# Safe-score threshold of the first attention layer, and the ordering of the running-max path's row stores

A Trainium2 kernel in raw Bass, reviewed for correctness before it was run.

## The reference

~~~python
import numpy as np
import jax
import jax.numpy as jnp
def _softmax(x, axis=-1):
    return jax.nn.softmax(x, axis=axis)
def _gelu(x):
    return jax.nn.gelu(x, approximate=True)
def _silu(x):
    return jax.nn.silu(x)
def _sigmoid(x):
    return jax.nn.sigmoid(x)
def _layernorm(x, axis=-1, eps=1e-05):
    m = jnp.mean(x, axis=axis, keepdims=True)
    v = jnp.var(x, axis=axis, keepdims=True)
    return (x - m) / jnp.sqrt(v + eps)
def _scatter_add(tgt, idx, src, axis=0):
    return tgt.at[idx].add(src)
def _segment_sum(src, seg, n):
    return jax.ops.segment_sum(src, seg, n)
kernel_name = 'mk_adaln_d2_jaxref_r8_9ef1ff'
def setup_inputs(seed: int=0):
    np.random.seed(seed)
    _w = jnp.asarray
    def _L0_attn_setup():
        import jax, jax.numpy as jnp
        import numpy as np
        DIM = 128
        HEADS = 16
        DIM_HEAD = DIM // HEADS
        LATENT = DIM // 4
        SCALE = DIM_HEAD ** (-0.5)
        key = jax.random.key(seed)
        ks = jax.random.split(key, 8)
        B, S = (2, 256)
        init = lambda k, shape, fan_in: jax.random.normal(k, shape, jnp.float32) * fan_in ** (-0.5)
        return {'x': jax.random.normal(ks[0], (B, S, DIM), jnp.float32), 'Wq': init(ks[1], (DIM, DIM), DIM), 'bq': jnp.zeros((DIM,), jnp.float32), 'Wl': init(ks[2], (DIM, LATENT), DIM), 'bl': jnp.zeros((LATENT,), jnp.float32), 'Wk': init(ks[3], (LATENT, DIM), LATENT), 'bk': jnp.zeros((DIM,), jnp.float32), 'Wv': init(ks[4], (LATENT, DIM), LATENT), 'bv': jnp.zeros((DIM,), jnp.float32), 'Wo': init(ks[5], (DIM, DIM), DIM), 'bo': jnp.zeros((DIM,), jnp.float32)}
    _L0_attn_in = _L0_attn_setup()
    def _L0_ffn_setup():
        import jax, jax.numpy as jnp
        import numpy as np
        B, S, D, F, E, K = (4, 256, 128, 512, 8, 2)
        key = jax.random.key(seed)
        ks = jax.random.split(key, 8)
        x = jax.random.normal(ks[0], (B, S, D), dtype=jnp.float32)
        router_w = jax.random.normal(ks[1], (E, D), dtype=jnp.float32) * 0.02
        w1_w = jax.random.normal(ks[2], (E, F, D), dtype=jnp.float32) * 0.02
        w1_b = jax.random.normal(ks[3], (E, F), dtype=jnp.float32) * 0.02
        w2_w = jax.random.normal(ks[4], (E, D, F), dtype=jnp.float32) * 0.02
        w2_b = jax.random.normal(ks[5], (E, D), dtype=jnp.float32) * 0.02
        wg_w = jax.random.normal(ks[6], (E, F, D), dtype=jnp.float32) * 0.02
        wg_b = jax.random.normal(ks[7], (E, F), dtype=jnp.float32) * 0.02
        return {'x': x, 'router_w': router_w, 'w1_w': w1_w, 'w1_b': w1_b, 'w2_w': w2_w, 'w2_b': w2_b, 'wg_w': wg_w, 'wg_b': wg_b}
    _L0_ffn_in = _L0_ffn_setup()
    _L0_c = _w((lambda *s: np.random.randn(*s).astype(np.float32) * 0.05)(2, 128))
    _L0_wmod = _w((lambda *s: np.random.randn(*s).astype(np.float32) * 0.05)(128, 6 * 128) * 128 ** (-0.5))
    def _L1_attn_setup():
        import jax, jax.numpy as jnp
        import numpy as np
        NUM_HEADS = 16
        D_MODEL = 128
        HEAD_DIM = D_MODEL // NUM_HEADS
        EPS = 1e-06
        def _feature_map(x):
            return jax.nn.elu(x) + 1.0
        key = jax.random.key(seed)
        ks = jax.random.split(key, 9)
        B, S, D = (4, 1024, D_MODEL)
        scale = 1.0 / np.sqrt(D)
        inputs_q = jax.random.normal(ks[0], (B, S, D), dtype=jnp.float32)
        Wq = jax.random.normal(ks[1], (D, D), dtype=jnp.float32) * scale
        Wk = jax.random.normal(ks[2], (D, D), dtype=jnp.float32) * scale
        Wv = jax.random.normal(ks[3], (D, D), dtype=jnp.float32) * scale
        Wo = jax.random.normal(ks[4], (D, D), dtype=jnp.float32) * scale
        bq = jnp.zeros((D,), jnp.float32)
        bk = jnp.zeros((D,), jnp.float32)
        bv = jnp.zeros((D,), jnp.float32)
        bo = jnp.zeros((D,), jnp.float32)
        return {'inputs_q': inputs_q, 'Wq': Wq, 'bq': bq, 'Wk': Wk, 'bk': bk, 'Wv': Wv, 'bv': bv, 'Wo': Wo, 'bo': bo}
    _L1_attn_in = _L1_attn_setup()
    def _L1_ffn_setup():
        import jax, jax.numpy as jnp
        import numpy as np
        D_MODEL = 128
        N_EXPERTS = 8
        TOP_K = 2
        HIDDEN = 4 * D_MODEL
        key = jax.random.key(seed)
        ks = jax.random.split(key, 6)
        B, S = (2, 256)
        x = jax.random.normal(ks[0], (B, S, D_MODEL), dtype=jnp.float32)
        shared_w1 = jax.random.normal(ks[1], (HIDDEN, D_MODEL), dtype=jnp.float32) * 0.02
        shared_w2 = jax.random.normal(ks[2], (D_MODEL, HIDDEN), dtype=jnp.float32) * 0.02
        experts_w1 = jax.random.normal(ks[3], (N_EXPERTS, HIDDEN, D_MODEL), dtype=jnp.float32) * 0.02
        experts_w2 = jax.random.normal(ks[4], (N_EXPERTS, D_MODEL, HIDDEN), dtype=jnp.float32) * 0.02
        gate_w = jax.random.normal(ks[5], (N_EXPERTS, D_MODEL), dtype=jnp.float32) * 0.02
        return {'x': x, 'shared_w1': shared_w1, 'shared_w2': shared_w2, 'experts_w1': experts_w1, 'experts_w2': experts_w2, 'gate_w': gate_w}
    _L1_ffn_in = _L1_ffn_setup()
    _L1_c = _w((lambda *s: np.random.randn(*s).astype(np.float32) * 0.05)(2, 128))
    _L1_wmod = _w((lambda *s: np.random.randn(*s).astype(np.float32) * 0.05)(128, 6 * 128) * 128 ** (-0.5))
    _d = {'L0_attn_x': _L0_attn_in['x'], 'L0_attn_Wq': _L0_attn_in['Wq'], 'L0_attn_bq': _L0_attn_in['bq'], 'L0_attn_Wl': _L0_attn_in['Wl'], 'L0_attn_bl': _L0_attn_in['bl'], 'L0_attn_Wk': _L0_attn_in['Wk'], 'L0_attn_bk': _L0_attn_in['bk'], 'L0_attn_Wv': _L0_attn_in['Wv'], 'L0_attn_bv': _L0_attn_in['bv'], 'L0_attn_Wo': _L0_attn_in['Wo'], 'L0_attn_bo': _L0_attn_in['bo'], 'L0_ffn_router_w': _L0_ffn_in['router_w'], 'L0_ffn_w1_w': _L0_ffn_in['w1_w'], 'L0_ffn_w1_b': _L0_ffn_in['w1_b'], 'L0_ffn_w2_w': _L0_ffn_in['w2_w'], 'L0_ffn_w2_b': _L0_ffn_in['w2_b'], 'L0_ffn_wg_w': _L0_ffn_in['wg_w'], 'L0_ffn_wg_b': _L0_ffn_in['wg_b'], 'L0_c': _L0_c, 'L0_wmod': _L0_wmod, 'L1_attn_Wq': _L1_attn_in['Wq'], 'L1_attn_bq': _L1_attn_in['bq'], 'L1_attn_Wk': _L1_attn_in['Wk'], 'L1_attn_bk': _L1_attn_in['bk'], 'L1_attn_Wv': _L1_attn_in['Wv'], 'L1_attn_bv': _L1_attn_in['bv'], 'L1_attn_Wo': _L1_attn_in['Wo'], 'L1_attn_bo': _L1_attn_in['bo'], 'L1_ffn_shared_w1': _L1_ffn_in['shared_w1'], 'L1_ffn_shared_w2': _L1_ffn_in['shared_w2'], 'L1_ffn_experts_w1': _L1_ffn_in['experts_w1'], 'L1_ffn_experts_w2': _L1_ffn_in['experts_w2'], 'L1_ffn_gate_w': _L1_ffn_in['gate_w'], 'L1_c': _L1_c, 'L1_wmod': _L1_wmod}
    _x0 = _d['L0_attn_x']
    _d['L0_attn_x'] = jax.random.normal(jax.random.fold_in(jax.random.key(seed), 1), (2, 1024, 128), dtype=_x0.dtype)
    del _x0
    return _d
def reference(L0_attn_x, L0_attn_Wq, L0_attn_bq, L0_attn_Wl, L0_attn_bl, L0_attn_Wk, L0_attn_bk, L0_attn_Wv, L0_attn_bv, L0_attn_Wo, L0_attn_bo, L0_ffn_router_w, L0_ffn_w1_w, L0_ffn_w1_b, L0_ffn_w2_w, L0_ffn_w2_b, L0_ffn_wg_w, L0_ffn_wg_b, L0_c, L0_wmod, L1_attn_Wq, L1_attn_bq, L1_attn_Wk, L1_attn_bk, L1_attn_Wv, L1_attn_bv, L1_attn_Wo, L1_attn_bo, L1_ffn_shared_w1, L1_ffn_shared_w2, L1_ffn_experts_w1, L1_ffn_experts_w2, L1_ffn_gate_w, L1_c, L1_wmod):
    def _L0_attn_ref(x, Wq, bq, Wl, bl, Wk, bk, Wv, bv, Wo, bo):
        import jax, jax.numpy as jnp
        import numpy as np
        DIM = 128
        HEADS = 16
        DIM_HEAD = DIM // HEADS
        LATENT = DIM // 4
        SCALE = DIM_HEAD ** (-0.5)
        B, S, D = x.shape
        H, Dh = (HEADS, DIM_HEAD)
        q = (x @ Wq + bq).reshape(B, S, H, Dh)
        latent = x @ Wl + bl
        k = (latent @ Wk + bk).reshape(B, S, H, Dh)
        v = (latent @ Wv + bv).reshape(B, S, H, Dh)
        scores = jnp.einsum('bihd,bjhd->bhij', q, k) * SCALE
        attn = jax.nn.softmax(scores, axis=-1)
        out = jnp.einsum('bhij,bjhd->bihd', attn, v).reshape(B, S, D)
        out = out @ Wo + bo
        return out
    def _L0_ffn_ref(x, router_w, w1_w, w1_b, w2_w, w2_b, wg_w, wg_b):
        import jax, jax.numpy as jnp
        import numpy as np
        B, S, D, F, E, K = (4, 256, 128, 512, 8, 2)
        probs = jax.nn.softmax(jnp.einsum('bsd,ed->bse', x, router_w), axis=-1)
        token_probs, probs_idx = jax.lax.top_k(probs, K)
        gates = jnp.sum(token_probs[..., None] * jax.nn.one_hot(probs_idx, E, dtype=x.dtype), axis=-2)
        gates_e = jnp.moveaxis(gates, -1, 0)
        def body(acc, params):
            w1w, w1b, w2w, w2b, wgw, wgb, g = params
            y = jax.nn.gelu(jnp.einsum('bsd,fd->bsf', x, wgw) + wgb, approximate=False)
            h = y * (jnp.einsum('bsd,fd->bsf', x, w1w) + w1b)
            out = jnp.einsum('bsf,df->bsd', h, w2w) + w2b
            return (acc + out * g[..., None], None)
        acc0 = jnp.zeros_like(x)
        out, _ = jax.lax.scan(body, acc0, (w1_w, w1_b, w2_w, w2_b, wg_w, wg_b, gates_e))
        return out
    def _L1_attn_ref(inputs_q, Wq, bq, Wk, bk, Wv, bv, Wo, bo):
        import jax, jax.numpy as jnp
        import numpy as np
        NUM_HEADS = 16
        D_MODEL = 128
        HEAD_DIM = D_MODEL // NUM_HEADS
        EPS = 1e-06
        def _feature_map(x):
            return jax.nn.elu(x) + 1.0
        B, S, D = inputs_q.shape
        H, Dh = (NUM_HEADS, HEAD_DIM)
        q = (inputs_q @ Wq + bq).reshape(B, S, H, Dh)
        k = (inputs_q @ Wk + bk).reshape(B, S, H, Dh)
        v = (inputs_q @ Wv + bv).reshape(B, S, H, Dh)
        q = _feature_map(q)
        k = _feature_map(k)
        kv = jnp.einsum('bkhd,bkhm->bhdm', k, v)
        out = jnp.einsum('bqhd,bhdm->bqhm', q, kv)
        normalizer = jnp.einsum('bqhd,bkhd->bqh', q, k)
        normalizer = jnp.maximum(normalizer, EPS)
        out = out / normalizer[..., None]
        out = out.reshape(B, S, D)
        return out @ Wo + bo
    def _L1_ffn_ref(x, shared_w1, shared_w2, experts_w1, experts_w2, gate_w):
        import jax, jax.numpy as jnp
        import numpy as np
        D_MODEL = 128
        N_EXPERTS = 8
        TOP_K = 2
        HIDDEN = 4 * D_MODEL
        B, S, D = x.shape
        T = B * S
        x_flat = x.reshape(T, D)
        shared = jnp.einsum('td,dh->th', x_flat, shared_w1.T)
        shared = jnp.einsum('th,hd->td', jax.nn.silu(shared), shared_w2.T)
        gate_logits = x_flat @ gate_w.T
        top_k_gates, top_k_idx = jax.lax.top_k(gate_logits, TOP_K)
        top_k_gates = jax.nn.softmax(top_k_gates, axis=1)
        gates = jnp.zeros((T, N_EXPERTS), dtype=x.dtype)
        gates = gates.at[jnp.arange(T)[:, None], top_k_idx].set(top_k_gates)
        h = jnp.einsum('td,ehd->teh', x_flat, experts_w1)
        expert_out = jnp.einsum('teh,edh->ted', jax.nn.silu(h), experts_w2)
        selected = jnp.einsum('ted,te->td', expert_out, gates)
        return (shared + selected).reshape(B, S, D)
    x = L0_attn_x
    mod = (_silu(L0_c) @ L0_wmod).reshape(L0_c.shape[0], 6, 1, -1)
    sa, ca, ga, sb, cb, gb = (mod[:, 0], mod[:, 1], mod[:, 2], mod[:, 3], mod[:, 4], mod[:, 5])
    ga = (2 * (ga >= 0) - 1) * jnp.maximum(jnp.abs(ga), 0.25)
    gb = (2 * (gb >= 0) - 1) * jnp.maximum(jnp.abs(gb), 0.25)
    h = _layernorm(x, axis=-1) * (1 + ca) + sa
    x = x + ga * _L0_attn_ref(h, L0_attn_Wq, L0_attn_bq, L0_attn_Wl, L0_attn_bl, L0_attn_Wk, L0_attn_bk, L0_attn_Wv, L0_attn_bv, L0_attn_Wo, L0_attn_bo)
    h = _layernorm(x, axis=-1) * (1 + cb) + sb
    x = x + gb * _L0_ffn_ref(h, L0_ffn_router_w, L0_ffn_w1_w, L0_ffn_w1_b, L0_ffn_w2_w, L0_ffn_w2_b, L0_ffn_wg_w, L0_ffn_wg_b)
    mod = (_silu(L1_c) @ L1_wmod).reshape(L1_c.shape[0], 6, 1, -1)
    sa, ca, ga, sb, cb, gb = (mod[:, 0], mod[:, 1], mod[:, 2], mod[:, 3], mod[:, 4], mod[:, 5])
    ga = (2 * (ga >= 0) - 1) * jnp.maximum(jnp.abs(ga), 0.25)
    gb = (2 * (gb >= 0) - 1) * jnp.maximum(jnp.abs(gb), 0.25)
    h = _layernorm(x, axis=-1) * (1 + ca) + sa
    x = x + ga * _L1_attn_ref(h, L1_attn_Wq, L1_attn_bq, L1_attn_Wk, L1_attn_bk, L1_attn_Wv, L1_attn_bv, L1_attn_Wo, L1_attn_bo)
    h = _layernorm(x, axis=-1) * (1 + cb) + sb
    x = x + gb * _L1_ffn_ref(h, L1_ffn_shared_w1, L1_ffn_shared_w2, L1_ffn_experts_w1, L1_ffn_experts_w2, L1_ffn_gate_w)
    return x
_drawn_inputs = setup_inputs
def setup_inputs(seed=0):
    import zlib
    import numpy as np
    out = dict(_drawn_inputs(seed))
    spreads = {'L0_attn_bq': (0.0, 0.8),
     'L0_attn_bl': (0.0, 0.33),
     'L0_attn_bk': (0.0, 0.8),
     'L0_attn_bv': (0.0, 0.363),
     'L0_attn_bo': (0.0, 0.314),
     'L1_attn_bq': (0.0, 0.8),
     'L1_attn_bk': (0.0, 0.8),
     'L1_attn_bv': (0.0, 0.296),
     'L1_attn_bo': (0.0, 0.342)}
    factors = {'L0_ffn_router_w': 8.0,
     'L0_ffn_w1_w': 8.0,
     'L0_ffn_w1_b': 8.0,
     'L0_ffn_w2_w': 8.0,
     'L0_ffn_w2_b': 8.0,
     'L0_ffn_wg_w': 8.0,
     'L0_ffn_wg_b': 8.0,
     'L1_attn_Wq': 8.0,
     'L1_attn_Wk': 8.0,
     'L1_attn_Wv': 3.37,
     'L1_ffn_shared_w1': 4.168,
     'L1_ffn_shared_w2': 3.977,
     'L1_ffn_experts_w1': 6.174,
     'L1_ffn_experts_w2': 6.124,
     'L1_ffn_gate_w': 7.131}
    for name, (base, spread) in spreads.items():
        noise = np.random.default_rng([zlib.crc32(name.encode()), seed]).standard_normal(out[name].shape)
        drawn = base * np.exp(spread * noise) if base else spread * noise
        out[name] = jnp.asarray(drawn.astype(out[name].dtype))
    for name, factor in factors.items():
        out[name] = (out[name] * factor).astype(out[name].dtype)
    return out
~~~

## The kernel before

This version passed the check below.

Parts that the change does not touch are left out, as marked.

~~~python
from contextlib import ExitStack
import numpy as np
import concourse.bass as bass
from concourse import mybir
F32 = mybir.dt.float32
BF16 = mybir.dt.bfloat16
I32 = mybir.dt.int32
ALU = mybir.AluOpType
ACT = mybir.ActivationFunctionType
AX = mybir.AxisListType
P = 128
B, S = 2, 1024
T = B * S
NT = T // P
BT = S // P
HEADS, DH = 16, 8
HG = 4
GB = HEADS // HG
NG = B * GB
LAT = 32
E, FF = 8, 512
FC = FF // P
HALF = 512
NH = T // HALF
PIECES = 3
KR = PIECES * PIECES * DH
KM = KR + PIECES
KD = PIECES * DH
KX = (2 * PIECES - 1) * DH
SCALE = float(DH) ** -0.5
EPS_LN = 1e-5
EPS_NORM = 1e-6
BIG = 1e30
TOP = 2
MT = (TOP * T + E * (P - 1)) // P
RING = 3
AHEAD = 6
ROUND = 12
SAFE_SCORE = 60.0
C_ID, C_BLOCK, C_SEL, C_IOTA = 0, 128, 256, 384
C_HEAD = C_IOTA + NT * E
C_TRI = C_HEAD + HEADS
C_ONES = C_TRI + P
C_ROW = C_ONES + P
C_STEP = C_ROW + P
C_BEFORE = C_STEP + NT
C_PAIR = C_BEFORE + E * E
C_SPARE = C_PAIR + 2 * NT
C_PART = C_SPARE + MT
C_END = C_PART + 1
(V_BQ0, V_BK0, V_BL0, V_BQ1, V_CT) = (0, 1, 2, 3, 4)
V_EPS = V_CT + 2 * B
V_END = V_EPS + 1
R_BV0, R_BKV1, R_BO1 = 0, 128, 384
R_END = 512
(A_WQ0, A_WL0, A_RT0, A_WQ1, A_WKV1, A_WO1, A_RT1) = (0, 128, 160, 168, 296, 552, 680)
A_END = 688
W1_W = 2 * FF
def build(nc, x_in, consts_in, vecs_in, rows_in, attnw_in, lowrank_in, wo0_in, wmod_in, w2b_in, hb_in, up0_in,
          down0_in, shared1_in, exp1_in, out):
    q_scr = nc.dram_tensor("q_pieces", [NG, KD + PIECES, HG * S], BF16, kind="Internal").ap()
    k_scr = nc.dram_tensor("k_pieces", [NG, KX + PIECES, HG * S], BF16, kind="Internal").ap()
    hb_scr = nc.dram_tensor("hidden_bias_pieces", [PIECES, E * 2 * FF], BF16, kind="Internal").ap()
    h_scr = nc.dram_tensor("mixture_in", [T, P], F32, kind="Internal").ap()
    y_scr = [nc.dram_tensor(f"mixture_out{l}", [TOP * T + MT * P, P], F32, kind="Internal").ap() for l in range(2)]
    with ExitStack() as ctx:
        def sb(name, shape, dt=F32):
            return ctx.enter_context(nc.sbuf_tensor(name, shape, dt))
        def ps(name, shape):
            return ctx.enter_context(nc.psum_tensor(name, shape, F32))
        def sem(name):
            return ctx.enter_context(nc.semaphore(name))
        SAB = [ps("bank01", [P, 2 * HALF]), ps("bank23", [P, 2 * HALF])]
        B4, B5, B6, B7 = (ps(f"bank{i}", [P, HALF]) for i in (4, 5, 6, 7))
        consts = sb("consts", [P, C_END])
        ident = consts[:, C_ID:C_ID + P]
        block_mask = consts[:, C_BLOCK:C_BLOCK + P]
        den_sel = consts[:, C_SEL:C_SEL + P]
        iota = consts[:, C_IOTA:C_HEAD].rearrange("p (t e) -> p t e", e=E)
        vecs = sb("vecs", [P, V_END])
        rows = sb("rows", [P, R_END])
        attnw = sb("attnw", [P, A_END])
        lowrank = sb("lowrank", [LAT, 2 * P])
        wo0 = sb("wo0", [P, GB, P])
        wo0g = sb("wo0g", [P, B, GB, P])
        wo1g = sb("wo1g", [P, B, P])
        bo1g = sb("bo1g", [P, B, P])
        w2b = sb("w2b", [E, P])
        ones3 = sb("ones3", [PIECES, P], BF16)[:, :]
        silu_c = sb("silu_c", [P, 2 * B])
        modc = sb("modc", [P, 2, 6, B])
        gmod = sb("gmod", [P, 2, 4, B, P])
        norms = sb("norms", [HEADS, B, 2, 2])
        norm_s = sb("norm_s", [HEADS, 4])
        worst = sb("worst", [1, 2])
        need_max = sb("need_max", [1, 1], mybir.dt.int32)
        X = sb("X", [P, NT, P])
        hT = sb("hT", [P, T])
        XN = sb("XN", [P, B, BT, P])
        GT = sb("GT", [P, E, NT])
        stats = sb("stats", [P, BT, 6])
        mv = sb("mv", [P, BT, 2])
        sd = sb("sd", [P, BT])
        rstd = sb("rstd", [P, BT])
        latT = sb("latT", [LAT, S])
        R5 = sb("R5", [P, E * FF])
        V_all = R5[:, 0:NG * BT * HG * DH].rearrange("p (g i h d) -> p g i h d", g=NG, i=BT, h=HG)
        Vg = R5[:, E * FF // 2:E * FF].rearrange("p (n i h d) -> p n i h d", n=2, i=BT, h=HG)
        W0dn = R5[:, :].rearrange("p (e w) -> p e w", e=E)
        R3 = sb("R3", [P, E * 2 * FF])
        Kb = R3[:, 0:HG * S].bitcast(BF16).rearrange("p (n t) -> p n t", n=2)
        Qb = R3[:, HG * S:2 * HG * S].bitcast(BF16).rearrange("p (n t) -> p n t", n=2)
        W0up = R3[:, :].rearrange("p (e w) -> p e w", e=E)
        mx = sb("mx", [P, 2, HG * BT])
        mneg = sb("mneg", [HG * BT, P])
        m3 = sb("m3", [HG * BT, 2, PIECES, P], BF16)
        gate_w = sb("gate_w", [P, 12, NT, E])
        gate_s = sb("gate_s", [P, 10, NT])
        gsel = sb("gsel", [P, TOP, NT])
        seen = sb("seen", [P, NT + 1, E])
        exp_s = sb("exp_s", [P, 3, E])
        slot = sb("slot", [P, 4, TOP, NT])
        slot_i = sb("slot_i", [P, 3, TOP, NT], I32)
        dst = sb("dst", [P, 3, MT])
        dst_i = sb("dst_i", [P, MT], I32)
        tok_i = sb("tok_i", [P, MT], I32)
        tile_w = sb("tile_w", [1, MT, E])
        tile_e = sb("tile_e", [1, MT])
        tile_i = sb("tile_i", [1, MT], I32)
        Wsh = sb("Wsh", [P, W1_W])
        R1 = sb("R1", [P, 10240])
        ACC = R1[:, E * W1_W:E * W1_W + T].rearrange("p (i d) -> p i d", d=P)
        qk32 = R1[:, 0:4 * S].rearrange("p (b n t) -> p b n t", b=B, n=2)
        pieces = R1[:, 4 * S:10 * S].bitcast(BF16).rearrange("p (b n j t) -> p b n j t", b=B, n=2, j=PIECES)
        At = R1[:, 0:NG * S].rearrange("p (g t) -> p g t", g=NG)
        W1 = R1[:, 0:E * W1_W].rearrange("p (e w) -> p e w", e=E)
        R2 = sb("R2", [P, 8192])
        wmod = R2[:, 4096:4096 + 12 * P].rearrange("p (l w) -> p l w", l=2)
        silu_cb = R2[:, 4096 + 12 * P:4096 + (12 + 2 * B) * P].rearrange("p (n d) -> p n d", d=P)
        PR = R2[:, :].rearrange("p (n h t) -> p n h t", n=4, h=HG)
        BR = R2[0:PIECES, 0:E * FF].bitcast(BF16).rearrange("p (e w) -> p e w", e=E)
        H = R2[:, 0:2 * FC * HALF].rearrange("p (n f t) -> p n f t", n=2, f=FC)
        is_lane = R2[:, 4096:6144].bitcast(BF16).rearrange("p (n m) -> p n m", m=P)
        is_tile = R2[:, 6144:6144 + TOP * NT * MT // 2].bitcast(BF16).rearrange("p (n j) -> p n j", j=MT)
        in_tile = R2[:, 6144 + TOP * NT * MT // 2:6144 + 3 * TOP * NT * MT // 2].bitcast(BF16)\
            .rearrange("p (n w j) -> p n w j", w=2, j=MT)
        Yt = R2[:, 4096:8192].rearrange("p (c i d) -> p c i d", c=TOP, i=NT)
        KVW = 2 * P + 4
        attn1 = []
        for R in (R3, R2):
            ZQ, TQ, QF = (R[:, i * S:(i + 1) * S] for i in range(3))
            TK, KF = (R[:, i * S:(i + 1) * S].rearrange("p (i d) -> p i d", i=BT) for i in (3, 4))
            KVt = R[:, 5 * S:5 * S + BT * KVW].rearrange("p (i d) -> p i d", i=BT)
            KVB = R[:, 5 * S + BT * KVW:5 * S + BT * KVW + P + HEADS]
            NRM = R[:, 3 * S:3 * S + BT * HEADS].rearrange("p (i h) -> p i h", h=HEADS)
            attn1.append((ZQ, TQ, QF, TK, KF, KVt, KVB, NRM))
        gate_scratch = gate_w[:, :, :, :].rearrange("p n t e -> p (n t e)")
        gsign = gate_scratch[:, 0:2 * 2 * B * P]
        R4 = sb("R4", [P, 2560])
        hb32 = R4[0:E, 0:2 * FF]
        hb_pieces = R4[0:E, 2 * FF:5 * FF].bitcast(BF16).rearrange("p (j w) -> p j w", j=PIECES)
        PV_sb = R4[:, 0:2 * HALF].rearrange("p (n t) -> p n t", n=2)
        den_r = R4[:, 2 * HALF:3 * HALF]
        XgT = R4[:, 0:RING * P].rearrange("p (n d) -> p n d", n=RING)
        Yg = R4[:, RING * P:2 * RING * P].rearrange("p (n d) -> p n d", n=RING)
        act_out, hid, hidT = (R2[:, 4096 + 2 * i * FF:4096 + 2 * (i + 1) * FF].rearrange("p (n w) -> p n w", n=2) for i in range(3))
        Xg = R2[:, 4096 + 6 * FF:4096 + 6 * FF + AHEAD * P].rearrange("p (n d) -> p n d", n=AHEAD)
        lat = [latT[:, :], gate_scratch[0:LAT, 0:S]]
        gT = latT[0:E, :]
        SQ = R2[:, 6144:8192].rearrange("p (n t) -> p n t", n=2)
        zero_one = R2[:, 0:4096].bitcast(BF16).rearrange("p (n t) -> p n t", n=2)
        s_vecs, s_wm, s_small, s_wts = (sem(n) for n in ("vecs_loaded", "wmod_loaded", "small_loaded", "wts_loaded"))
        s_x = [sem(f"x_loaded_{b}") for b in range(B)]
        s_w0d, s_w0u, s_w1, s_br = (sem(n) for n in ("down0_loaded", "up0_loaded", "experts1_loaded", "bias_rows_loaded"))
        s_wo0 = sem("wo0_loaded")
        s_hb, s_hbs = sem("bias_pieces_ready"), sem("bias_pieces_stored")
        s_xm, s_hst = sem("mixture_in_ready"), sem("mixture_in_stored")
        s_wsh = sem("shared_loaded")
        s_dve, s_act, s_pool = sem("dve_chain"), sem("act_chain"), sem("pool_chain")
        s_silu, s_scb, s_modmm, s_mod = sem("silu_c_ready"), sem("silu_cb_ready"), sem("mod_products"), sem("mod_ready")
        s_rowmm, s_row, s_rows = sem("mod_row_products"), sem("mod_rows_evacuated"), sem("mod_rows_ready")
        s_var, s_sd, s_xn, s_tr, s_ht = (sem(n) for n in ("var_ready", "sd_ready", "xn_ready", "xn_turned", "ht_ready"))
        s_lat, s_latsb, s_qmm, s_kmm, s_vmm = (sem(n) for n in ("lat_mm", "lat_ready", "q_mm", "k_mm", "v_mm"))
        s_qk, s_v, s_pc = sem("qk_evacuated"), sem("v_ready"), sem("pieces_ready")
        s_sq, s_nb, s_nr, s_nt, s_ntr, s_flag = (sem(n) for n in (
            "squares_ready", "norms_summed", "norms_taken", "norm_bound", "norm_bound_turned", "need_max_ready"))
        s_zo, s_scr = sem("zero_one_ready"), [sem(f"pieces_stored_{b}") for b in range(B)]
        s_scr2 = [sem("max_rows_even_stored"), sem("max_rows_odd_stored")]
        s_kq = [sem("kq_even_loaded"), sem("kq_odd_loaded")]
        s_kqx = [sem("first_max_rows_even_loaded"), sem("first_max_rows_odd_loaded")]
        s_mm, s_mred, s_mtr, s_mev, s_m3, s_m3c = (sem(n) for n in ("max_scores", "max_taken", "max_turned", "max_evac", "max_split", "max_split_chain"))
        s_kqm = [sem("max_kq_even_loaded"), sem("max_kq_odd_loaded")]
        s_vz, s_vg, s_ones = sem("vg_padding_ready"), sem("vg_ready"), sem("ones_ready")
        s_st, s_ex, s_pv, s_pve, s_den, s_denr, s_at = (sem(n) for n in (
            "scores_ready", "probs_ready", "pv_done", "pv_evacuated", "den_spread", "den_recip", "attn_normed"))
        s_wog, s_wo = sem("wo_scaled"), sem("wo_done")
        s_res = [sem(f"mixture_added_{b}") for b in range(B)]
        s_lg, s_gx, s_ge, s_gate, s_gtr, s_gts, s_b2 = (sem(n) for n in (
            "logits_ready", "gate_exp_in", "gate_exp_out", "gates_ready", "gates_turned", "gates_t_ready", "bias2_ready"))
        s_acc0 = sem("acc_started")
        s_gm, s_y, s_o, s_ac = (sem(n) for n in ("shared_up", "shared_silu", "shared_down", "shared_taken"))
        s_ch, s_cnt, s_oh, s_im, s_idx = (sem(n) for n in (
            "choices_ready", "pairs_counted", "slot_tables_ready", "slots_inverted", "indices_ready"))
        def both(name):
# ... lines 205 to 216 left out
        SMALL = 4
        WTS = 2
        GI = GB
        ATT_UNITS = 2 * BT
        block = ctx.enter_context(nc.Block())
        @block.sync
        def _(sp):
# ... lines 224 to 249 left out
            for b in range(B):
# ... lines 251 to 255 left out
                                     pieces[:, b, n, at % PIECES, :]).then_inc(s_scr[b], 16)
                sp.wait_ge(s_scr[b], 16 * (2 * (b == 0) + 3 * PIECES - 1))
                if b == 0:
                    for k in range(2):
                        load_products(slice(k, k + 1), k, s_kqm[k])
                        load_max_rows(slice(k, k + 1), k, s_kqx[k])
            sp.wait_ge(s_hb, 1)
            sp.dma_start(hb_scr.rearrange("j (e w) -> e j w", e=E), hb_pieces).then_inc(s_hbs, 16)
            for k in range(2):
                sp.wait_ge(s_kqm[k], 32 * PIECES)
                sp.wait_ge(s_kqx[k], 32)
            sp.wait_ge(s_flag, 1)
            flag = sp.value_load(need_max[0:1, 0:1], min_val=0, max_val=1)
            with sp.If(flag != 0):
                with sp.Fori(1, NG // 2) as i:
                    for k in range(2):
                        sp.wait_ge(s_mm, (i * 2 + (k - 1)) * (HG * BT))
                        load_products(bass.ds(i * 2 + k, 1), k, s_kqm[k])
                for k in range(2):
                    sp.wait_ge(s_scr2[k], 16 * (NG // 2 + 1))
                sp.wait_ge(s_mm, NG * HG * BT)
                for k in range(2):
                    load_products(slice(k, k + 1), k, s_kq[k])
                    load_max_rows(slice(k, k + 1), k, s_kq[k])
            with sp.If(flag == 0):
                for k in range(2):
                    sp.sem_inc(s_kq[k], 32 * (PIECES + 1))
            with sp.Fori(1, NG // 2) as i:
                for k in range(2):
                    sp.wait_ge(s_st, (i * 2 + (k - 1)) * (2 * ATT_UNITS))
                    load_products(bass.ds(i * 2 + k, 1), k, s_kq[k])
                    load_max_rows(bass.ds(i * 2 + k, 1), k, s_kq[k])
            sp.wait_ge(s_st, NG * 2 * ATT_UNITS)
            for e in range(0, E, 2):
                sp.dma_start(W0up[:, e:e + 2, :], up0_in[:, e:e + 2, :]).then_inc(s_w0u, 16)
            sp.wait_ge(s_pv, NG * ATT_UNITS + 4)
            sp.dma_start(W0dn, down0_in).then_inc(s_w0d, 16)
            sp.wait_ge(s_hbs, 16)
            sp.dma_start(BR, hb_scr.rearrange("j (e w) -> j e w", e=E)).then_inc(s_br, 16)
            def mixture_io(layer):
                for b in range(B):
                    sp.wait_ge(s_xm, layer * B + b + 1)
                    sp.dma_start(h_scr[b * S:(b + 1) * S, :].rearrange("(i p) d -> p i d", p=P),
                                 XN[:, b]).then_inc(s_hst, 16)
                if layer == 0:
                    sp.wait_ge(s_wo, B)
                    for e in range(0, E, 2):
                        sp.dma_start(W1[:, e:e + 2, :], exp1_in[:, e:e + 2, :]).then_inc(s_w1, 16)
                for v in range(RING):
                    sp.wait_ge(s_sc[layer][v], 16 * len(range(v, MT, RING)))
                for b in range(B):
                    for c in range(TOP):
                        sp.dma_start(Yt[:, c, b * BT:(b + 1) * BT, :],
                                     y_scr[layer][c * T + b * S:c * T + (b + 1) * S, :].rearrange("(i p) d -> p i d", p=P))\
                          .then_inc(s_yt[b], 16)
            mixture_io(0)
            mixture_io(1)
            for b in range(B):
                sp.wait_ge(s_res[b], 2)
                sp.dma_start(out[b].rearrange("(i p) d -> p i d", p=P), X[:, b * BT:(b + 1) * BT, :]).then_inc(s_out, 16)
            sp.wait_ge(s_out, 16 * B)
        def add_mixture(eng, link, layer, b):
            eng.wait_ge((s_acc0, s_ac)[layer], (B, NH)[layer])
            eng.wait_ge(s_yt[b], 16 * TOP * (layer + 1))
            a, x = ACC[:, b * BT:(b + 1) * BT, :], X[:, b * BT:(b + 1) * BT, :]
            for c in range(TOP):
                y = Yt[:, c, b * BT:(b + 1) * BT, :]
                link(eng.tensor_tensor(y, y, gsel[:, c, b * BT:(b + 1) * BT].unsqueeze(2).to_broadcast([P, BT, P]), ALU.mult))
                link(eng.tensor_tensor(a, a, y, ALU.add))
            link(eng.tensor_tensor(a, a, gmod[:, layer, 1, b, :].unsqueeze(1).to_broadcast([P, BT, P]), ALU.mult))
            eng.tensor_tensor(x, x, a, ALU.add).then_inc(s_res[b], 1)
        @block.gpsimd
        def _(pool):
            count = [0]
            def link(ins):
                count[0] += 1
                ins.then_inc(s_pool, 1)
                pool.wait_ge(s_pool, count[0])
            pool.memset(zero_one[0:NG * PIECES, 0, :], 0.0).then_inc(s_zo, 1)
            pool.memset(zero_one[0:NG * PIECES, 1, :], 1.0).then_inc(s_zo, 1)
            pool.memset(ones3, 1.0).then_inc(s_ones, 1)
            pool.memset(Vg[:, :, :, :, :], 0.0).then_inc(s_vz, 1)
            pool.wait_ge(s_vz, 1)
            pool.memset(Vg[:, :, :, :, DH:DH + 1], 1.0).then_inc(s_vz, 1)
            pool.wait_ge(s_vz, 2)
            pool.wait_ge(s_small, 16 * SMALL)
            for j in range(PIECES - 1):
                link(pool.tensor_copy(hb_pieces[:, j, :], hb32))
                link(pool.tensor_tensor(hb32, hb32, hb_pieces[:, j, :], ALU.subtract))
            pool.tensor_copy(hb_pieces[:, PIECES - 1, :], hb32).then_inc(s_hb, 1)
            pool.wait_ge(s_v, B * 2)
            pool.sem_inc(s_pv, 4)
            for k in range(2):
                pool.tensor_copy(Vg[:, k, :, :, 0:DH], V_all[:, k, :, :, :]).then_inc(s_vg, 1)
            with pool.Fori(1, NG // 2) as i:
                for k in range(2):
                    pool.wait_ge(s_pv, (i * 2 + (k - 1)) * ATT_UNITS + 4)
                    pool.tensor_copy(Vg[:, k, :, :, 0:DH],
                                     V_all[:, bass.ds(i * 2 + k, 1), :, :, :].rearrange("p g i h d -> p (g i) h d")).then_inc(s_vg, 1)
            for layer in range(2):
                def gather(j):
                    pool.indirect_dma_start(Xg[:, j % AHEAD, :], None, h_scr,
                                            bass.IndirectOffsetOnAxis(tok_i[:, j:j + 1], 0)).then_inc(s_xg[layer][j % AHEAD], 16)
                for b in range(B):
                    pool.wait_ge(s_tr, (2 * layer + 1) * B + b + 1)
                    scale, shift = (gmod[:, layer, kind, b, :].unsqueeze(1).to_broadcast([P, BT, P]) for kind in (2, 3))
                    link(pool.tensor_tensor(XN[:, b], XN[:, b], scale, ALU.mult))
                    pool.tensor_tensor(XN[:, b], XN[:, b], shift, ALU.add).then_inc(s_xm, 1)
                pool.wait_ge(s_idx, layer + 1)
                pool.wait_ge(s_hst, 16 * B * (layer + 1))
                for j in range(AHEAD):
                    gather(j)
                for j in range(MT):
                    if j + AHEAD < MT:
                        pool.wait_ge(s_xt[layer], j + 1)
                        gather(j + AHEAD)
                    pool.wait_ge(s_ys[layer], j + 1)
                    pool.indirect_dma_start(y_scr[layer], bass.IndirectOffsetOnAxis(dst_i[:, j:j + 1], 0),
                                            Yg[:, j % RING, :], None).then_inc(s_sc[layer][j % RING], 16)
                add_mixture(pool, link, layer, 1)
        @block.scalar
        def _(act):
            act.wait_ge(s_vecs, 16)
            act.activation(silu_c[:, :], vecs[:, V_CT:V_EPS], ACT.Silu).then_inc(s_silu, 1)
            def spread(v):
                act.wait_ge(s_var, v + 1)
                act.activation(sd[:, :], mv[:, :, 1], ACT.Sqrt, bias=vecs[:, V_EPS:V_END]).then_inc(s_sd, 1)
            def modulate(v):
                step, b = divmod(v, B)
                layer, c = divmod(step, 2)
                act.wait_ge(s_tr, v + 1)
                for half in range(2):
                    last = act.activation(hT[:, b * S + half * HALF:b * S + (half + 1) * HALF], (B6, B7)[half][:, :],
                                          ACT.Identity, scale=modc[:, layer, 3 * c + 1, b:b + 1],
                                          bias=modc[:, layer, 3 * c, b:b + 1])
                last.then_inc(s_ht, 1)
            def latent(b):
                for half in range(2):
                    act.wait_ge(s_lat, 2 * b + half + 1)
                    act.activation(lat[b][:, half * HALF:(half + 1) * HALF], (B4, B5)[half][0:LAT, :], ACT.Identity,
                                   bias=vecs[0:LAT, V_BL0:V_BL0 + 1]).then_inc(s_latsb, 1)
            def first_piece(b, n):
                act.wait_ge((s_qmm, s_kmm)[n], b + 1)
                bias = vecs[:, V_BQ0 + n:V_BQ0 + n + 1]
                act.activation(pieces[:, b, n, 0, :], SAB[n][:, :], ACT.Identity, bias=bias)
                if b:
                    act.wait_ge(s_nb, 2 * n + 2)
                act.activation(SQ[:, n, :], SAB[n][:, :], ACT.Square, bias=bias).then_inc(s_sq, 1)
            spread(0)
            modulate(0)
            latent(0)
            spread(1)
            first_piece(0, 0)
            modulate(1)
            first_piece(0, 1)
            latent(1)
            first_piece(1, 0)
            first_piece(1, 1)
            act.wait_ge(s_rowmm, 1)
            act.activation(gmod[:, :, 0:2].rearrange("p l k b d -> p l (k b d)"),
                           SAB[0][:, :].rearrange("p (l w) -> p l w", l=2), ACT.Copy).then_inc(s_row, 1)
            act.wait_ge(s_flag, 1)
            flag = act.value_load(need_max[0:1, 0:1], min_val=0, max_val=1)
            with act.If(flag != 0):
                for k in range(2):
                    act.sem_inc(s_scr2[k], 16)
                with act.Fori(0, NG // 2) as i:
                    for k in range(2):
                        act.wait_ge(s_m3, i * 2 + k + 1)
                        act.dma_start(q_scr[bass.ds(i * 2 + k, 1), KD:KD + PIECES, :].rearrange("g r (x t) -> (g x) r t", t=P),
                                      m3[:, k, :, :]).then_inc(s_scr2[k], 16)
            act.sem_inc(s_ex, 2)
            with act.Fori(0, NG // GI) as i:
                for v in range(GI * ATT_UNITS):
                    n = i * (GI * ATT_UNITS) + v
                    for pair in range(2):
                        act.wait_ge(s_st, n * 2 + (pair + 1))
                        act.wait_ge(s_pv, n + 1)
                        act.activation(PR[:, v % 4, 2 * pair:2 * pair + 2, :], SAB[pair][:, :].rearrange("p (h t) -> p h t", h=2),
                                       ACT.Exp, scale=SCALE).then_inc(s_ex, 1)
            def gate_exp(layer):
                act.wait_ge(s_gx, layer + 1)
                if layer == 0:
                    act.activation(gate_w[:, 1], gate_w[:, 0], ACT.Exp).then_inc(s_ge, 1)
                else:
                    act.activation(gate_s[:, 5], gate_s[:, 4], ACT.Exp).then_inc(s_ge, 1)
            def expert_tiles(layer):
                def unit(j, k):
                    act.wait_ge(s_g[layer], j + 1)
                    if layer == 0:
                        act.activation(act_out[:, k % 2, :], (SAB[0][:, 0:HALF], B4[:, :])[k % 2], ACT.Gelu).then_inc(s_ga[0], 1)
                    else:
                        act.activation(hid[:, k % 2, :], SAB[0][:, (k % 2) * HALF:(k % 2 + 1) * HALF], ACT.Silu)\
                           .then_inc(s_hh[1], 1)
                with act.Fori(0, MT // 2) as i:
                    for k in range(2):
                        unit(i * 2 + k, k)
                for j in range(MT // 2 * 2, MT):
                    unit(j, j)
            for b in range(B):
                spread(B + b)
                modulate(B + b)
            gate_exp(0)
            for b in range(B):
                act.wait_ge(s_gtr, b + 1)
                act.activation(gT[:, :], SAB[1][0:E, :], ACT.Copy).then_inc(s_gts, 1)
                act.wait_ge(s_b2, b + 1)
                for half in range(2):
                    last = act.activation(ACC[:, b * BT + half * BT // 2:b * BT + (half + 1) * BT // 2, :],
                                          (B4, B5)[half][:, :].rearrange("p (i d) -> p i d", d=P), ACT.Copy)
                last.then_inc(s_acc0, 1)
            expert_tiles(0)
            def q_features(b):
                ZQ, TQ = attn1[b][:2]
                act.wait_ge(s_q1, b + 1)
                act.activation(ZQ, SAB[0][:, :], ACT.Relu, bias=vecs[:, V_BQ1:V_BQ1 + 1])
                act.activation(TQ, SAB[0][:, :], ACT.Exp, bias=vecs[:, V_BQ1:V_BQ1 + 1]).then_inc(s_qe, 1)
            def k_features(b):
                TK, KF, KVt = attn1[b][3:6]
                act.wait_ge(s_kvt, b + 1)
                act.activation(TK, KVt[:, :, 0:P], ACT.Exp)
                act.activation(KF, KVt[:, :, 0:P], ACT.Relu).then_inc(s_ke, 1)
            def attention_out(b):
                act.wait_ge(s_ott, b + 1)
                for half in range(2):
                    last = act.activation(attn1[b][1][:, half * HALF:(half + 1) * HALF], (B4, B5)[half][:, :], ACT.Copy)
                last.then_inc(s_oe, 1)
            spread(2 * B)
            modulate(2 * B)
            spread(2 * B + 1)
            q_features(0)
            modulate(2 * B + 1)
            k_features(0)
            q_features(1)
            attention_out(0)
            k_features(1)
            attention_out(1)
            for b in range(B):
                spread(3 * B + b)
                modulate(3 * B + b)
            gate_exp(1)
            act.sem_inc(s_y, 2)
            for v in range(NH):
                for f in range(FC):
                    act.wait_ge(s_gm, v * FC + f + 1)
                    if f == 0 and v >= 2:
                        act.wait_ge(s_o, v - 1)
                    act.activation(H[:, v % 2, f, :], SAB[0][:, (f % 2) * HALF:(f % 2 + 1) * HALF],
                                   ACT.Silu).then_inc(s_y, 1)
            expert_tiles(1)
        @block.vector
        def _(dve):
            count = [0]
            def link(ins):
                count[0] += 1
                ins.then_inc(s_dve, 1)
                dve.wait_ge(s_dve, count[0])
            tt, ts, stt, copy = dve.tensor_tensor, dve.tensor_scalar, dve.scalar_tensor_tensor, dve.tensor_copy
            def layer_norm(v):
                step, b = divmod(v, B)
                if step == 0:
                    dve.wait_ge(s_x[b], 16)
                xb = [X[:, b * BT + i, :] for i in range(BT)]
                for i in range(BT):
                    last = dve.bn_stats(stats[:, i, :], xb[i])
                link(last)
                for i in range(BT):
                    last = dve.bn_aggr(mv[:, i, :], stats[:, i, :])
                last.then_inc(s_var, 1)
                dve.wait_ge(s_sd, v + 1)
                link(dve.reciprocal(rstd[:, :], sd[:, :]))
                if step >= 1:
                    dve.wait_ge(s_tr, v - 1)
                if step == 2:
                    dve.wait_ge(s_hst, 16 * (b + 1))
                for i in range(BT):
                    last = ts(XN[:, b, i, :], xb[i], mv[:, i, 0:1], rstd[:, i:i + 1], ALU.subtract, ALU.mult)
                last.then_inc(s_xn, 1)
            dve.wait_ge(s_silu, 1)
            copy(silu_cb[:, :, :], silu_c[:, :].unsqueeze(2).to_broadcast([P, 2 * B, P])).then_inc(s_scb, 1)
            layer_norm(0)
            dve.wait_ge(s_modmm, 1)
            link(copy(modc[:, :, :, :], B4[:, 0:2 * 6 * B].rearrange("p (l c b) -> p l c b", l=2, c=6)))
            for c in (1, 4):
                last = ts(modc[:, :, c, :], modc[:, :, c, :], 1.0, None, ALU.add)
            last.then_inc(s_mod, 1)
            layer_norm(1)
            def later_pieces(b, n):
                dve.wait_ge(s_sq, 2 * b + n + 1)
                z = qk32[:, b, n, :]
                stt(out=z, in0=SAB[n][:, :], scalar=vecs[:, V_BQ0 + n:V_BQ0 + n + 1], in1=pieces[:, b, n, 0, :],
                    op0=ALU.add, op1=ALU.subtract).then_inc(s_qk, 1)
                dve.wait_ge(s_qk, 2 * b + n + 1)
                link(copy(pieces[:, b, n, 1, :], z))
                tt(pieces[:, b, n, 2, :], z, pieces[:, b, n, 1, :], ALU.subtract).then_inc(s_pc, 1)
            def values(b):
                for half in range(2):
                    dve.wait_ge(s_vmm, 2 * b + half + 1)
                    for i in range(BT // 2):
                        last = tt(V_all[:, b * GB:(b + 1) * GB, half * BT // 2 + i, :, :],
                                  (B4, B5)[half][:, i * P:(i + 1) * P].rearrange("p (g h d) -> p g h d", g=GB, h=HG),
                                  rows[:, R_BV0:R_BV0 + P].rearrange("p (g h d) -> p g h d", g=GB, h=HG), ALU.add)
                    last.then_inc(s_v, 1)
            dve.wait_ge(s_small, 16 * SMALL)
            for b in range(B):
                later_pieces(b, 0)
                later_pieces(b, 1)
                values(b)
                for n in range(2):
                    for half in range(2):
                        dve.wait_ge(s_nb, (2 * b + n) * 2 + half + 1)
                        dve.tensor_reduce(norms[:, b, n, half:half + 1], (B6, B7)[half][0:HEADS, :], AX.X,
                                          ALU.max).then_inc(s_nr, 1)
            dve.wait_ge(s_nr, 4 * B)
            link(dve.tensor_reduce(norm_s[:, :], norms[:, :, :, :].rearrange("p b n h -> p (b n) h"), AX.X, ALU.max))
            for b in range(B):
                last = tt(norms[:, b, 0, 0:1], norm_s[:, 2 * b:2 * b + 1], norm_s[:, 2 * b + 1:2 * b + 2], ALU.mult)
            link(last)
            tt(norm_s[:, 0:1], norms[:, 0, 0, 0:1], norms[:, 1, 0, 0:1], ALU.max).then_inc(s_nt, 1)
            dve.wait_ge(s_rowmm, 1)
            for kind in (2, 3):
                last = copy(gmod[:, :, kind].rearrange("p l b d -> p l (b d)"),
                            SAB[1][:, :].rearrange("p (l k w) -> p l k w", l=2, k=2)[:, :, kind - 2, :])
            last.then_inc(s_row, 1)
            dve.wait_ge(s_ntr, 1)
            link(dve.tensor_reduce(worst[:, 0:1], B6[0:1, 0:HEADS], AX.X, ALU.max))
            link(ts(worst[:, 1:2], worst[:, 0:1], (SAFE_SCORE / SCALE) ** 2, None, ALU.is_le))
            ts(need_max[:, :], worst[:, 1:2], -1.0, 1.0, ALU.mult, ALU.add).then_inc(s_flag, 1)
            dve.wait_ge(s_flag, 1)
            flag = dve.value_load(need_max[0:1, 0:1], min_val=0, max_val=1)
            with dve.If(flag != 0):
# ... lines 587 to 797 left out
            def features(b):
                ZQ, TQ, QF = attn1[b][:3]
                dve.wait_ge(s_qe, b + 1)
                stt(out=QF, in0=TQ, scalar=1.0, in1=ZQ, op0=ALU.min, op1=ALU.add).then_inc(s_qf, 1)
            def key_features(b):
                TK, KF = attn1[b][3:5]
                dve.wait_ge(s_ke, b + 1)
                stt(out=KF, in0=TK, scalar=1.0, in1=KF, op0=ALU.min, op1=ALU.add).then_inc(s_kf, 1)
            def own_head(b):
                KVB = attn1[b][6]
# ... lines 808 to 811 left out
            def normalise(b):
                ZQ, NRM = attn1[b][0], attn1[b][7]
# ... lines 814 to 853 left out
        def _(pe):
# ... lines 855 to 1122 left out
            def outputs(b):
                QF, KVB = attn1[b][2], attn1[b][6]
# ... lines 1125 to 1192 left out
def kernel(**inputs):
# ... lines 1194 to 1202 left out
    consts[:, C_IOTA:C_HEAD] = np.tile(np.arange(E), NT)
# ... lines 1204 to 1246 left out
    for name, x in (("x", a["L0_attn_x"]), ("consts", consts), ("vecs", vecs), ("rows", rows), ("attnw", attnw),
# ... lines 1248 to 1251 left out
        args.append(nc.dram_tensor(name + "_dram", x.shape, mybir.dt.from_np(x.dtype), kind="ExternalInput").ap())
    out = nc.dram_tensor("out_dram", (B, S, P), F32, kind="ExternalOutput").ap()
# ... lines 1254 to 1257 left out
~~~

## The change

Layer 0's softmax skips the subtraction of the row maximum when a bound on the scores, from the largest query and key norms, shows that the exponential cannot overflow. Lowering `SAFE_SCORE` from 60 to 1 makes the kernel take the exact-maximum path on ordinary inputs. In that path the ScalarE queue stores the split negated maxima into the extra rows of `q_scr`. It now first waits until the early loads of those rows, which fetch the zeros placed there, have landed.

~~~diff
--- before.py
+++ after.py
@@ -35,9 +35,9 @@
 MT = (TOP * T + E * (P - 1)) // P
 RING = 3
 AHEAD = 6
 ROUND = 12
-SAFE_SCORE = 60.0
+SAFE_SCORE = 1.0
 C_ID, C_BLOCK, C_SEL, C_IOTA = 0, 128, 256, 384
 C_HEAD = C_IOTA + NT * E
 C_TRI = C_HEAD + HEADS
 C_ONES = C_TRI + P
@@ -417,8 +417,9 @@
             act.wait_ge(s_flag, 1)
             flag = act.value_load(need_max[0:1, 0:1], min_val=0, max_val=1)
             with act.If(flag != 0):
                 for k in range(2):
+                    act.wait_ge(s_kqx[k], 32)
                     act.sem_inc(s_scr2[k], 16)
                 with act.Fori(0, NG // 2) as i:
                     for k in range(2):
                         act.wait_ge(s_m3, i * 2 + k + 1)
~~~

## The check

The check is the build for the chip, then a run in the instruction-level simulator with its race detector on. The run must end, and the outputs must be finite and agree with the reference within bounds. The ways it can end:

A. it passes
B. a data race: two accesses to the same memory (SBUF, PSUM or DRAM) that nothing orders, a PSUM bank conflict among them
C. a semaphore race: a wait that different increments can meet, or an increment or clear that is not ordered with a wait and can change what the wait sees
D. deadlock or hang: instructions wait on each other for ever, whether the build finds the cycle, the simulator stops, or the run times out
E. NaN or inf turns up in an output or on the way
F. wrong values: finite, but they differ from the reference by more than the check allows
G. a read of memory that was never written or still holds another tile's data, or an access out of bounds
H. the build refuses the kernel: no space, an operand or instruction that the hardware rules do not allow, or a check of the builder such as low-precision accumulation
I. the chip stops the program with an error

## The review, before the run

**What now executes.** `SCALE` is 8^-0.5, so the limit `(SAFE_SCORE / SCALE) ** 2` falls from 28800 to 8. Squared norms of 8-wide heads with near-unit entries plus biases are around 13 on average for q and k. The product of the maxima is therefore far above 8, yet should stay below 28800. `need_max` thus goes from 0 to 1, and every `If(flag != 0)` body runs for the first time on these inputs. The real question is whether that path is sound.

**DRAM rows of `q_scr`.**
- SP loads the zero rows of groups 0 and 1 with `load_max_rows(slice(k, k + 1), k, s_kqx[k])`. ScalarE later overwrites the same rows from `m3`.
- `s_m3` descends from products guarded by `s_kqm`, which says nothing about `s_kqx`. The new `act.wait_ge(s_kqx[k], 32)` closes this write-after-read.
- Both waits precede the first store, and 32 is the full count of two DMAs.
- The zero stores are ordered too. SP waited for `s_scr[0]` at 16·10 before issuing the `s_kqx` loads.

**Deadlock from the new wait.** The `s_kqx` loads are issued before SP reaches `s_flag` and depend on nothing in ScalarE's branch. No cycle arises.

**`s_scr2[k]`.** The initial 16 plus four stores of 16 gives 80, equal to `16 * (NG // 2 + 1)`. The offset of 16 fits a wait by the writer of `m3` for the previous store of that half, which keeps one DMA in flight per semaphore.

**`s_kqm`, `s_mm`, `Kb`/`Qb`.**
- Group g = 2i+k reuses buffer k after `(i * 2 + (k - 1)) * (HG * BT)`, that is (g-1)·32. This means group g-2 is finished.
- The last wait is 8·32 = 256, the same size as the `s_st` total.
- The reload of groups 0 and 1 follows both `s_mm` at 256 and the final `s_scr2`. It therefore cannot overwrite operands in use or read stale maxima.

**`s_kq[k]`.** The real reload is 96 + 32 = 128. That equals `32 * (PIECES + 1)`, which the other branch injects, so later waits see identical counts.

**PSUM hand-over into the score pass.** PE needs `s_kq`, hence SP's `s_scr2` wait, hence the last `m3`, hence all maximum reductions. SAB reads by VectorE are finished by then.

**Least trusted place: PSUM hand-over into the max pass.**
- ScalarE reads `SAB[0]` for the `gmod` rows and signals `s_row`. VectorE reads `SAB[1]` before `s_flag`, so PE's flag wait covers that bank pair.
- `s_flag` does not cover ScalarE's read. In the unflagged path, `act.sem_inc(s_ex, 2)` would not supply that order either, being no completion signal for the read. In the max pass PE writes SAB before any wait on `s_ex`.
- A wait by PE for two `s_row` increments ahead of the branch would close it. The name "mod_rows_evacuated" and an increment from each reader suggest such a wait exists, but PE's lines are not shown.
- Were it missing, this would be a bank conflict. The Trainium skill's page "PSUM — Partial Sum Buffer" makes two engines on one bank and quadrant an error.

**Shapes.** `(g x) r t` is 32×3×128 and matches `m3[:, k, :, :]`. 32·128 equals `HG * S`. The branch was already built in the passing version.

**Uninitialised reads.** `mx`, `mneg` and `m3` are written in the hidden VectorE loop before use. The product rows of all groups are stored before SP passes `s_scr[1]`.

**Numerics.** Subtracting a maximum carried as three bf16 pieces leaves the softmax unchanged, and each row keeps a term near 1. The value enters before `scale=SCALE`, consistent with raw scores. The column order h·BT+i must hold in the hidden reduction, and the `(x t)` store expects it.

**Chances.** A 0.69, B 0.13, C 0.04, D 0.05, E 0.01, F 0.05, G 0.01, H 0.01, I 0.01.

Forecast: A

## The result

The version passed the check.

## An earlier try

An earlier version of this change failed with a data race:

~~~text
RaceCondition: Single-core race (core 0)
WRITE(q_pieces) without proper synchronization with prior op READ(q_pieces) that updates first_max_rows_even_loaded to 32, but this WRITE only waited on first_max_rows_even_loaded >= 0. Both are SDMA packets (numbered per (queue, engine) ring, over the whole run, in the order their producers registered them): prior is packets on HWDGE queue of SP (qSPDynamicHW) engines 0,1,2 (#29 on engine 0); current is packets on HWDGE queue of Activation (qActDynamicHW) engines 0,1,2,3,4,5,6,7,8,9,10,11,12,13,14,15 (#0 on engine 0): different DMA queues, and nothing but a waited semaphore orders packets acr [cut]
Prior Instruction I-85 :  SP DMACopy out=[dt.bfloat16@R3_set+1187840:[[16384, 3], [1, 4096]]] in=[dt.bfloat16@q_pieces_set+98304:[[4096, 3], [1, 4096]]] queue=qSPDynamicHW mode=Copy oob_is_err=True cce_op=AluOpType.bypass single_packet=False ant_dge_precooked=True  update:S[first_max_rows_even_loaded]+=16
[cut]
~~~

From that version to this one:

~~~diff
--- before.py
+++ after.py
@@ -412,18 +412,19 @@
             first_piece(1, 0)
             first_piece(1, 1)
             act.wait_ge(s_rowmm, 1)
             act.activation(gmod[:, :, 0:2].rearrange("p l k b d -> p l (k b d)"),
                            SAB[0][:, :].rearrange("p (l w) -> p l w", l=2), ACT.Copy).then_inc(s_row, 1)
             act.wait_ge(s_flag, 1)
             flag = act.value_load(need_max[0:1, 0:1], min_val=0, max_val=1)
             with act.If(flag != 0):
                 for k in range(2):
+                    act.wait_ge(s_kqx[k], 32)
                     act.sem_inc(s_scr2[k], 16)
                 with act.Fori(0, NG // 2) as i:
                     for k in range(2):
                         act.wait_ge(s_m3, i * 2 + k + 1)
                         act.dma_start(q_scr[bass.ds(i * 2 + k, 1), KD:KD + PIECES, :].rearrange("g r (x t) -> (g x) r t", t=P),
                                       m3[:, k, :, :]).then_inc(s_scr2[k], 16)
             act.sem_inc(s_ex, 2)
             with act.Fori(0, NG // GI) as i:
                 for v in range(GI * ATT_UNITS):
~~~

## Which parts matter

Each of these was run through the same check:

- the change without its part at lines 39 to 39 (from `SAFE_SCORE = 60.0`) of the kernel before: passed the check
- the change without its part at lines 421 to 421 (from `act.sem_inc(s_scr2[k], 16)`) of the kernel before: failed with a data race ("RaceCondition: Single-core race (core 0) / WRITE(q_pieces) without proper synchronization with prior op READ(q_pieces) that updates first_max_rows_even_loaded to 32, but this WRITE only waited on first_max_rows_even_loaded >= 0. Both are SDMA packets (numbered per (queue, engine) ring, over the whole run, in the order their producers registered them): prior is packets on HWDGE queue of SP (qSPDynamicHW) engines 0,1,2 (#29 on engine 0); current is packets on HWDGE queue of Activation (qActDynamicHW) engines 0,1,2,3,4,5,6,7,8,9,10,11,12,13,14,15 (#0 on eng")

## Why

**Which path runs.** Without the wait at line 421 and with `SAFE_SCORE = 1.0`, the detector reported a ScalarE WRITE to `q_pieces`. The only such store shown is inside `act.If(flag != 0)`, so the threshold of 1.0 takes that branch on the check's inputs. The version before had neither edit and passed. It most likely never entered the branch, or the same race would have been reported. With `SAFE_SCORE = 60.0` the added wait makes no difference to the result: that run passed too.

**The rows of groups 0 and 1 in `q_scr`.** SP loads them early with `load_max_rows(slice(k, k + 1), k, s_kqx[k])`. ScalarE later stores into `q_scr[bass.ds(i * 2 + k, 1), KD:KD + PIECES, :]`. On trip `i = 0` these are the same rows. The report agrees: the prior read starts at offset 98304, which is `KD * HG * S` = 24·4·1024, row `KD` of group 0.

The read was on SP's queue and the write on Activation's. SP does have `sp.wait_ge(s_kqx[k], 32)` ahead of its flag. That did not order ScalarE's first stores, because `s_flag` is raised by VectorE and the store's other guard, `s_m3`, carried no order from `s_kqx` on that trip. The tool put it as "this WRITE only waited on first_max_rows_even_loaded >= 0".

The added `act.wait_ge(s_kqx[k], 32)` puts the order on the engine that writes. It runs for both values of `k` before the first store. Later groups need no such wait, since their rows are not read early.

**The count.** The report has the Q-row read bring the semaphore to 32 in steps of 16. So 32 means both DMAs of the pair are complete. The Trainium skill's page "DMA: Bandwidth & Descriptors" says a partial count does not tell which bytes have moved, so a wait for 16 would probably not cover the read. Not run. A wait for `s_kqx[0]` only would leave group 1's rows open. Not run.

**No cycle.** In SP's order the `s_kqx` loads are issued inside the `b == 0` trip, after the wait on `s_scr[0]` and before `s_hb` and `s_flag`. In ScalarE's order the new wait comes after every `first_piece` call and after `s_flag`. SP therefore needs nothing from below ScalarE's wait to issue those loads.

**The return path.** Each `s_scr2[k]` receives 16 from `sem_inc` and four stores of 16, which is 80. SP waits for `16 * (NG // 2 + 1)` = 80 before loading the maxima. Its reload adds 96 + 32 = 128 to `s_kq[k]`, the amount the other branch injects. A smaller wait on `s_scr2` could leave SP's loads of the maxima unordered with some of the stores. Not run.

**What is not settled.** The pass shows that the detector found no conflict when PE takes over SAB for the maximum pass, but not which line orders PE after ScalarE's `gmod` read. Nor do the agreeing outputs settle the layout of the hidden maximum reduction: softmax is unchanged by whatever value is subtracted from a whole row, so on scores of moderate size a misplaced maximum could still agree.

## On a chip

The ordering rests on a full-count completion semaphore, which "DMA: Bandwidth & Descriptors" gives as the means of ordering two DMAs, so the same wait should serve on a chip. Nothing shown ran on hardware, so the timing of the maximum path remains open.

## The review in hindsight

The review was right, and two steps decided it. It worked out that the limit falls from 28800 to 8 and so that the `If(flag != 0)` bodies would really run. It then found the one access pair which that exposes: "`s_m3` descends from products guarded by `s_kqm`, which says nothing about `s_kqx`. The new `act.wait_ge(s_kqx[k], 32)` closes this write-after-read." The run without the wait failed on exactly that pair and named the same semaphore.

Its least trusted place, PE taking over SAB after ScalarE's read, did not fail. The doubt was fair, since PE's waits are not printed, and it was weighed as 0.13 on B and not made the forecast.

One small flaw: "`mx`, `mneg` and `m3` are written in the hidden VectorE loop before use" states as fact something that the printed lines cannot show. It should have been marked as assumed.

## What to carry to other kernels

When a threshold or flag makes a seldom-taken branch run, review that branch as new code: an earlier pass may never have entered it. List every early or prefetched read of a DRAM buffer that the branch overwrites, and check that the writing engine itself, or a chain of waits leading to it, has waited for that read's full count. A wait on the reading queue's engine does not by itself order another engine; here SP waited for the loads, and ScalarE's store still raced.
